# A change to a kernel

A Trainium2 kernel in raw Bass. Each change is traced through the code before it is run; then its result is given, and at the end why.

## The inputs

The reference program's inputs, by name, type and shape:

~~~text
x: float32 [4, 256, 128]
ctx_1024: float32 [4, 1601, 128]
mask_Bx1xSxS2_if1: int32 [4, 1, 256, 1601]
L0_xattn_Wqkv: float32 [384, 128]
L0_xattn_Wout: float32 [128, 128]
L0_xattn_b_out: float32 [128]
L0_xattn_Wgate: float32 [128, 128]
L0_xattn_b_gate: float32 [128]
L0_xattn_gamma: float32 [128]
L0_xattn_beta: float32 [128]
L0_ffn_weight: float32 [128, 128]
L0_ffn_aux_weight1: float32 [128, 128]
L0_ffn_aux_weight2: float32 [128, 128]
L0_ffn_bias: float32 [128]
L1_xattn_wq: float32 [128, 128]
L1_xattn_bq: float32 [128]
L1_xattn_wk: float32 [128, 128]
L1_xattn_bk: float32 [128]
L1_xattn_wv: float32 [128, 128]
L1_xattn_bv: float32 [128]
L1_xattn_wo: float32 [128, 128]
L1_xattn_bo: float32 [128]
L1_ffn_gate_W: float32 [128, 8]
L1_ffn_gate_b: float32 [8]
L1_ffn_expert_W: float32 [8, 128, 128]
L1_ffn_expert_b: float32 [8, 128]
~~~

## The kernel

This version passes the check below. Parts that the changes do not touch are left out, as marked.

~~~python
from contextlib import ExitStack, contextmanager
import concourse.bass as bass
from concourse import mybir
import numpy as np
NB, SQ, SK, D = 4, 256, 1601, 128
H, HD = 16, 8
E = 8
NT = NB * SQ
KT = (SK + 127) // 128
LAST = SK - 128 * (KT - 1)
SKP = 128 * KT
HG = 4
NG = H // HG
# ... lines 14 to 34 left out
def stage(nc, G, carried=()):
    used = list(carried)
    def sem(name):
        used.append(nc.alloc_semaphore(name=name))
        return used[-1]
    G["sem"] = sem
    yield
    nc.clear_and_free_semaphores(used)
    nc.all_engine_barrier()
CHUNKS = [(0, 4), (4, 7), (7, 10), (10, KT)]
NC = len(CHUNKS)
CHUNK_KEYS = [(128 * t0, min(128 * t1, SK)) for t0, t1 in CHUNKS]
class KeyInputs:
    def __init__(self, nc, G, ctx):
        def sb(name, shape):
            return ctx.enter_context(nc.sbuf_tensor(name, shape, F32))
        self.G = G
        self.tok = sb("ctx_tokens", [128, KT, D])
        self.ct = sb("ctx_turned", [128, SK])
        self.w = {n: sb(f"w_{n}", [128, 128]) for n in ("L0_wk", "L0_wk_swap", "L0_wv", "L1_wk", "L1_wv")}
        self.bk = sb("bk", [128, 1])
        tables = G["q_side"][:, 2:4].rearrange("p s h n -> p (s h n)").bitcast(F32)
        self.rc, self.rs = tables[:, 0:SK], tables[:, SK:2 * SK]
        self.tok_in, self.ct_in = ([nc.alloc_semaphore(name=f"{a}_in{n}") for n in range(NC)] for a in ("tok", "ct"))
        self.w_in, self.tables_in = (nc.alloc_semaphore(name=n) for n in ("w_in", "tables_in"))
        self.sems = [*self.tok_in, *self.ct_in, self.w_in, self.tables_in]
# ... lines 61 to 67 stand in the diff
        sp.dma_start(self.tok[:, t0:full, :],
                     self.G["ctx"][b, 128 * t0:128 * full].rearrange("(t p) d -> p t d", p=128)).then_inc(self.tok_in[n], 16)
        if t1 == KT:
            sp.dma_start(self.tok[0:LAST, KT - 1, :], self.G["ctx"][b, SK - LAST:SK]).then_inc(self.tok_in[n], 16)
    def load_turned(self, sp, b, n):
        k_0, k_1 = CHUNK_KEYS[n]
        sp.dma_start(self.ct[:, k_0:k_1], self.G["ctx_t"][b, :, k_0:k_1]).then_inc(self.ct_in[n], 16)
    def start(self, sp):
        for dst, src in self.q_loads:
            sp.dma_start(dst[:], src).then_inc(self.qw_in, 16)
        for dst, src in self.loads:
            sp.dma_start(dst[:, :], src).then_inc(self.w_in, 16)
        for n in range(NC):
            self.load_tokens(sp, 0, n)
# ... lines 82 to 87 stand in the diff
    T_BANK, K1_BANK, V0_BANK, V1_BANK = 0, 1, 2, 3
    K0_BANK, K0S_BANK = (4, 6), (5, 7)
    with ExitStack() as ctx:
        def sb(name, shape, dt=F32):
            return ctx.enter_context(nc.sbuf_tensor(name, shape, dt))
        def sem(name):
            return G["sem"](name)
        kst, qst = G["k_side"], G["q_side"]
        tok, ct, w, bk, rc, rs = inputs.tok, inputs.ct, inputs.w, inputs.bk, inputs.rc, inputs.rs
        tok_in, ct_in, w_in, tables_in, loads = inputs.tok_in, inputs.ct_in, inputs.w_in, inputs.tables_in, inputs.loads
        gb = G["gamma_beta"]
        cn = sb("ctx_normed", [128, 2, 512])
        stats = sb("row_stats", [128, KT, 6])
        mv = sb("mean_var", [128, KT, 2])
        rstd = sb("rstd", [128, KT])
        k0 = sb("k0", [128, 3, 512])
        kp0 = sb("k0_parts", [128, 2, 3, 512], BF16)
        k1 = sb("k1", [128, 2, 512])
        kp1 = sb("k1_parts", [128, 2, 3, 512], BF16)
        v0 = sb("v0", [128, 2, 4, H, VC])
        v1 = sb("v1", [128, 2, 4, H, VC])
        k0_stored, k1_stored, v0_stored, v1_stored = ([sem(f"{a}_stored{s}") for s in range(2)]
                                                      for a in ("k0", "k1", "v0", "v1"))
        (first_in, init, stats_ready, var_ready, dev_ready, rstd_ready, normed, turned, cn_ready, k1_ready, k1_taken,
         v1_ready, v1_copied, k0_ready, k0_cos, k0_sin, v0_ready, v0_copied, k0_full, hi0, rest0, mid0, lo0,
         rest1, mid1, lo1, stats_seen, rows_in,
         tokens_free, turned_free, v0_leaves, k0_leaves) = (sem(n) for n in (
            "first_in", "init", "stats_ready", "var_ready", "dev_ready", "rstd_ready", "normed", "turned", "cn_ready",
# ... lines 116 to 119 left out
        block = ctx.enter_context(nc.Block())
# ... lines 121 to 123 left out
        def _(sp):
            def chunk(b, n, is_last):
                c, s = NC * b + n, n % 2
                (t0, t1), (k_0, k_1) = CT[n], CK[n]
                if not is_last:
                    sp.wait_ge(turned, c + 1)
                    sp.sem_inc(tokens_free, 1)
                    inputs.load_tokens(sp, b + 1, n)
                sp.wait_ge(v1_copied, c + 2)
                sp.sem_inc(turned_free, 1)
                sp.dma_start(G["v_dram"][1, b, :, t0:t1], v1[:, s, 0:t1 - t0]).then_inc(v1_stored[s], 16)
                if not is_last:
                    inputs.load_turned(sp, b + 1, n)
                sp.wait_ge(v0_copied, c + 2)
                sp.sem_inc(v0_leaves, 1)
                sp.dma_start(G["v_dram"][0, b, :, t0:t1], v0[:, s, 0:t1 - t0]).then_inc(v0_stored[s], 16)
                sp.wait_ge(lo1, c + 3)
                sp.dma_start(G["k_dram"][1, b, :, :, k_0:k_1], kp1[:, s, :, 0:k_1 - k_0]).then_inc(k1_stored[s], 16)
                sp.wait_ge(lo0, c + 3)
                sp.sem_inc(k0_leaves, 1)
                sp.dma_start(G["k_dram"][0, b, :, :, k_0:k_1], kp0[:, s, :, 0:k_1 - k_0]).then_inc(k0_stored[s], 16)
            for s in range(2):
                for stored in (k0_stored, k1_stored, v0_stored, v1_stored):
                    sp.sem_inc(stored[s], 16)
# ... lines 148 to 158 stand in the diff
                    sp.wait_ge(stored[s], 16 * (NB * NC // 2 + 1))
            sp.wait_ge(rows_in, 16 * 2 * NB)
        @block.tensor
        def _(pe):
            for free in (v0_ready,):
                pe.sem_inc(free, 1)
            pe.wait_ge(w_in, 16 * len(loads))
            def turn(b, n):
                c = NC * b + n
                n = n % NC
                t0, t1 = CT[n]
                pe.wait_ge(normed, c + 1)
                if not (isinstance(c, int) and c == 0):
                    pe.wait_ge(cn_ready, c)
                for t in range(t0, t1):
                    r = rows_of(t)
                    last = pe.transpose(ps[:, T_BANK, 128 * (t - t0):128 * (t - t0) + r], tok[0:r, t, :],
                                        G["ident"][0:r, 0:r])
                last.then_inc(turned, 1)
            def key_product(bank, weights, x, width):
                return pe.matmul(ps[:, bank, 0:width], w[weights][:], x, start=True, stop=True)
            def value_product(bank, weights, x, n):
# ... lines 181 to 208 left out
        def _(act):
# ... lines 210 to 213 left out
            act.wait_ge(w_in, 16 * len(loads))
# ... lines 215 to 224 left out
            def copy_values(c, n, v, bank, ready, stored, copied):
# ... lines 226 to 228 left out
                for a0, a1 in ((t0, t1),) if t1 < KT else ((t0, t1 - 1), (t1 - 1, t1)):
                    r = rows_of(a1 - 1)
                    src = ps[0:r, bank, 128 * (a0 - t0):128 * (a1 - t0)].rearrange("p (t h d) -> p t h d", h=H, d=HD)
                    last = act.activation(v[0:r, n % 2, a0 - t0:a1 - t0, :, 0:HD], src, ACT.Copy)
# ... lines 233 to 292 left out
        def _(dve):
# ... lines 294 to 327 left out
                dve.tensor_tensor(a2, ps[:, K0S_BANK[s], 0:wd], rs[:, k_0:k_1], ALU.mult).then_inc(k0_sin, 1)
                dve.wait_ge(k0_cos, c + 1)
                dve.wait_ge(k0_sin, c + 3)
                dve.tensor_tensor(a, a, a2, ALU.add).then_inc(k0_full, 1)
                dve.wait_ge(k0_full, c + 1)
                dve.wait_ge(k0_stored[s], 16 * (NC // 2 * b + n // 2 + 1))
                dve.tensor_copy(kp0[:, s, 0, 0:wd], a).then_inc(hi0, 1)
                dve.wait_ge(hi0, c + 1)
                dve.tensor_tensor(a, a, kp0[:, s, 0, 0:wd], ALU.subtract).then_inc(rest0, 1)
                dve.wait_ge(rest0, c + 1)
                dve.tensor_copy(kp0[:, s, 1, 0:wd], a).then_inc(mid0, 1)
                if n == 0 or not is_last:
                    normalise(c + NC - 1, (n + NC - 1) % NC)
                if not is_last:
                    row_stats(b + 1, c + NC, n, True)
            dve.wait_ge(tables_in, 32)
            for n in range(NC):
                row_stats(0, n, n, False)
                if n < NC - 1:
                    normalise(n, n)
            with dve.Fori(0, NB - 1) as b:
                for n in range(NC):
# ... lines 350 to 356 stand in the diff
        sq = ctx.enter_context(nc.sbuf_tensor(f"ln_sq_{tag}", [128, NT], F32))
        rstd = ctx.enter_context(nc.sbuf_tensor(f"ln_rstd_{tag}", [128, 2 * PER], F32))
        sems = [G["sem"](f"{n}_{tag}") for n in
                ("ln_mean", "ln_centred", "ln_squared", "ln_var", "ln_dev", "ln_rstd", "ln_spread", "ln_normed")]
        mean, centred, squared, var, dev, rstd_ready, spread, normed = sems
# ... lines 362 to 367 stand in the diff
                pe.matmul(ps[:, n, :], ones_mean[:], src[:, half(n)], start=True, stop=True).then_inc(mean, 1)
            for n in range(2):
                pe.wait_ge(squared, n + 1)
                for t in range(PER * n, PER * (n + 1)):
                    last = pe.matmul(ps[:, 2 + n, t:t + 1], sq[:, 128 * t:128 * t + 128], ones_mean[:, 0:1],
                                     start=True, stop=True)
                last.then_inc(var, 1)
            for n in range(2):
                pe.wait_ge(rstd_ready, n + 1)
                for t in range(PER):
                    k = PER * n + t
                    last = pe.matmul(ps[:, 4 + n, 128 * t:128 * t + 128], rstd[:, k:k + 1].broadcast_to((128, 128)),
                                     G["ident"][:], start=True, stop=True)
                last.then_inc(spread, 1)
        @block.scalar
        def _(act):
            act.preload_act_table(ACT.Sqrt)
            for n in range(2):
                act.wait_ge(centred, n + 1)
                act.activation(sq[:, half(n)], dst[:, half(n)], ACT.Square).then_inc(squared, 1)
            for n in range(2):
                cols = slice(PER * n, PER * (n + 1))
                act.wait_ge(var, n + 1)
                act.activation(rstd[:, cols], ps[:, 2 + n, cols], ACT.Sqrt, bias=G["eps"][:, 0:1]).then_inc(dev, 1)
        @block.vector
        def _(dve):
            for n in range(2):
                dve.wait_ge(mean, n + 1)
                dve.tensor_tensor(dst[:, half(n)], src[:, half(n)], ps[:, n, :], ALU.subtract).then_inc(centred, 1)
            for n in range(2):
                cols = slice(PER * n, PER * (n + 1))
                dve.wait_ge(dev, n + 1)
                dve.reciprocal(rstd[:, cols], rstd[:, cols]).then_inc(rstd_ready, 1)
            for n in range(2):
                dve.wait_ge(spread, n + 1)
                dve.tensor_tensor(dst[:, half(n)], dst[:, half(n)], ps[:, 4 + n, :], ALU.mult).then_inc(normed, 1)
                if affine is not None:
                    dve.wait_ge(normed, n + 1)
                    dve.tensor_scalar(dst[:, half(n)], dst[:, half(n)], affine[:, 0:1], affine[:, 1:2],
                                      ALU.mult, ALU.add)
def load_fixed_rows(eng, G, slot, heads, n_heads, done):
    eng.dma_start(G["k_side"][0:BIAS_ROWS, slot, heads, :],
                  G["bias_k"].unsqueeze(1).broadcast_to((BIAS_ROWS, n_heads, SKP))).then_inc(done, 16)
    eng.dma_start(G["k_side"][SHIFT_ROW:HEAD_ROW, slot, heads, :], G["ones_rows"][:, 0:n_heads]).then_inc(done, 16)
def load_keys(sp, G, layer, b, slot, done, terms=range(len(TERMS))):
    kd = G["k_dram"][layer, b].rearrange("(h d) s k -> d s h k", d=HD)
    for n in terms:
        kpart = TERMS[n][1]
        r = HEAD_ROW + HD * n
        sp.dma_start(G["k_side"][r:r + HD, slot, :, 0:SK], kd[:, kpart, :, :]).then_inc(done, 16)
def load_queries(sp, G, layer, b, slot, done, terms=range(len(TERMS))):
    copies = 2 if layer == 0 else 1
    src = G["q_dram"][layer].rearrange("(h d) s (b n) -> d s b h n", d=HD, n=SQ)
    for n in terms:
        qpart = TERMS[n][0]
        r = HEAD_ROW + HD * n
        for s in range(copies):
# ... lines 425 to 431 stand in the diff
            return ctx.enter_context(nc.sbuf_tensor(f"{name}{layer}", shape, dt))
        def sem(name):
# ... lines 434 to 445 stand in the diff
        def _(sp):
            if layer == 1:
# ... lines 448 to 455 stand in the diff
        def _(pool):
            if layer == 0:
                pool.memset(G["q_side"][64:96, 0:2].rearrange("p s h n -> p (s h n)").bitcast(F32), 0.0)
        @block.tensor
        def _(pe):
            if layer == 0:
                pe.wait_ge(w_in, 16 * len(loads))
            for n in range(2):
                last = pe.matmul(ps[:, n, :], wq[:], xn[:, 512 * n:512 * n + 512], start=True, stop=True)
                if layer == 0:
                    last = pe.matmul(ps[:, 2 + n, :], wqs[:], xn[:, 512 * n:512 * n + 512], start=True, stop=True)
            last.then_inc(q_ready, 1)
        @block.vector
        def _(dve):
            if layer == 0:
                dve.wait_ge(w_in, 16 * len(loads))
            dve.wait_ge(q_ready, 1)
            pq = ps[:, 0:2, :].rearrange("p a (b n) -> p (a b) n", n=SQ)
            pqs = ps[:, 2:4, :].rearrange("p a (b n) -> p (a b) n", n=SQ)
            if layer == 0:
                for b in range(NB):
                    dve.tensor_tensor(q[:, b, :], pq[:, b, :], rc[:], ALU.mult).then_inc(qc, 1)
                    dve.tensor_tensor(q2[:, b, :], pqs[:, b, :], rs[:], ALU.mult).then_inc(qs, 1)
                dve.wait_ge(qc, NB)
                dve.wait_ge(qs, NB)
                dve.tensor_tensor(q[:], q[:], q2[:], ALU.add).then_inc(q_full, 1)
            else:
                dve.tensor_scalar(q[:], pq, bq[:, 0:1], float(np.float32(1.0 / np.sqrt(HD))), ALU.add, ALU.mult)\
                   .then_inc(q_full, 1)
            flat = q[:].rearrange("p b n -> p (b n)")
            dve.wait_ge(q_full, 1)
            dve.tensor_copy(qp[:, 0, :], flat).then_inc(hi, 1)
            dve.wait_ge(hi, 1)
            dve.tensor_tensor(flat, flat, qp[:, 0, :], ALU.subtract).then_inc(rest, 1)
            dve.wait_ge(rest, 1)
            dve.tensor_copy(qp[:, 1, :], flat).then_inc(mid, 1)
            dve.wait_ge(mid, 1)
            dve.tensor_tensor(qp[:, 2, :], flat, qp[:, 1, :], ALU.subtract).then_inc(lo, 1)
def attention(nc, G, layer, att):
    ps, kst, qst, checks = G["ps"], G["k_side"], G["q_side"], G["checks"]
    bias = layer == 0
    QS = 2 if bias else 1
    with ExitStack() as ctx:
        def sb(name, shape, dt=F32):
            return ctx.enter_context(nc.sbuf_tensor(f"{name}{layer}", shape, dt))
        def sem(name):
            return G["sem"](f"{name}_{layer}")
# ... lines 503 to 511 left out
        (k_in, q_in, v_in, v_tile, sampled, sample_used, max_turned, shift_ready,
         shift_in, scores_ready, probs_ready, probs_used, acc_ready, acc_copied, picked, den_ready,
         den_below, den_inside, all_inside, batch_done, init, v_slot_free, slot_free, later_in) = (sem(n) for n in (
# ... lines 515 to 518 left out
        if bias:
            gq = sb("bias_q", [BIAS_ROWS, KT, SQ], BF16)
            mask_q = sb("mask_q", [128, SK // 2 + 1], I32)
            const_in, fixed_in, odd_clear, first_rows, bias_rows, mask_in, mask_seen = (
                sem(n) for n in ("const_in", "fixed_in", "odd_clear", "first_rows", "bias_rows", "mask_in", "mask_seen"))
# ... lines 524 to 526 left out
        block = ctx.enter_context(nc.Block())
        @block.sync
        def _(sp):
            def load_v(b, slot):
                sp.dma_start(v[:, slot], G["v_dram"][layer, b]).then_inc(v_in, 16)
# ... lines 532 to 546 left out
            for dst, src in G["later" if bias else "last"].values():
                sp.dma_start(dst[:], src).then_inc(later_in, 16)
# ... lines 549 to 551 left out
            with sp.Fori(0, NB - 1) as b:
# ... lines 553 to 555 left out
                load_queries(sp, G, layer, b + 1, (b + 1) % 2, q_in)
                sp.wait_ge(k_in, 16 * len(TERMS) * (b + 1))
                load_keys(sp, G, layer, b + 1, (b + 1) % 2, k_in)
# ... lines 559 to 563 left out
            sp.wait_ge(later_in, 16 * len(G["later" if bias else "last"]))
        @block.gpsimd
        def _(pool):
            pool.memset(vfix[:].rearrange("p s h c -> p (s h c)"), 0.0).then_inc(init, 1)
            pool.memset(zeros[:], 0.0).then_inc(init, 1)
            pool.wait_ge(init, n_init)
            if bias:
                pool.memset(qst[64:96, 2:4].rearrange("p s h n -> p (s h n)").bitcast(F32), 0.0).then_inc(odd_clear, 1)
                pool.wait_ge(odd_clear, 1)
            with pool.Fori(0, NB) as b:
                with pool.Fori(0, KT // 2) as i:
                    for s in range(2):
                        pool.wait_ge(v_in, 16 * (b + 1))
                        pool.wait_ge(probs_used, NG * KT * b + NG)
                        pool.wait_ge(probs_used, NG * (KT * b + 2 * i + s) + 1)
                        pool.tensor_copy(vfix[:, s:s + 1, :, 0:VC], v[:, b % 2, bass.ds(2 * i + s, 1), :, :])\
                            .then_inc(v_tile, 1)
                pool.wait_ge(probs_used, NG * (KT * b + KT - 1))
                pool.sem_inc(v_slot_free, 1)
                pool.tensor_copy(vfix[:, 0, :, 0:VC], v[:, b % 2, KT - 1, :, :]).then_inc(v_tile, 1)
        @block.scalar
        def _(act):
            act.wait_ge(init, n_init)
            act.preload_act_table(ACT.Exp)
            act.sem_inc(probs_ready, 2)
            def exp(n, g, rows=128):
                act.wait_ge(scores_ready, n + 1 + NG)
                act.wait_ge(probs_used, n + 1)
                s = g % 2
                act.activation(p[0:rows, g, :], ps[0:rows, 2 * s:2 * s + 2, :].rearrange("p a n -> p (a n)"),
                               ACT.Exp).then_inc(probs_ready, 1)
            with act.Fori(0, NB) as b:
                with act.Fori(0, KT // 4) as i:
                    for u in range(4):
                        for g in range(NG):
                            exp(b * TB + (4 * i + u) * NG + g, g)
                for g in range(NG):
                    exp(b * TB + (KT - 1) * NG + g, g, LAST)
        @block.tensor
        def _(pe):
# ... lines 604 to 623 left out
            def turn_maxima(b):
                pe.wait_ge(sample_used, 2 * NG * (b + 1) + 2)
                for c in range(2):
                    last = pe.transpose(ps[0:H, 6, 128 * c:128 * c + 128], mx[:, c, :], G["ident"][:])
# ... lines 628 to 667 left out
            def batch(b, is_last):
# ... lines 669 to 686 left out
                for k in range(2):
                    for g in range(NG):
                        last = pe.matmul(ps[:, 6 + k, 0:SQ], G["pick"][:, k, g, :], oacc[:, g * SQ:(g + 1) * SQ],
# ... lines 690 to 700 left out
        def _(dve):
# ... lines 702 to 734 left out
            def batch(b, is_last):
# ... lines 736 to 752 left out
                dst = att[:, bass.ds(b * SQ, SQ)]
# ... lines 754 to 759 left out
                dve.tensor_tensor(dst, ps[:, 6, 0:SQ], rden[:], ALU.mult).then_inc(batch_done, 1)
                dve.wait_ge(den_inside, b + 1)
                dve.wait_ge(batch_done, b + 2)
                dve.scalar_tensor_tensor(out=inside[:], in0=dst, scalar=0.0, in1=inside[:],
                                         op0=ALU.mult, op1=ALU.is_lt).then_inc(all_inside, 1)
                dve.wait_ge(all_inside, b + 1)
                dve.tensor_reduce(checks[:, bass.ds(layer * NB + b, 1)], inside[:], AX.X, ALU.min)
# ... lines 767 to 776 left out
def decide(nc, G, layer):
    cols = (0, NB) if layer == 0 else (NB, 6 * NB)
    ps, checks = G["ps"], G["checks"]
    with ExitStack() as ctx:
        least = ctx.enter_context(nc.sbuf_tensor(f"least{layer}", [128, 1], F32))
        lowest = ctx.enter_context(nc.sbuf_tensor(f"lowest{layer}", [1, 1], F32))
        least_ready, turned, lowest_ready = (G["sem"](f"{n}{layer}") for n in ("least_ready", "least_turned", "lowest_ready"))
        block = ctx.enter_context(nc.Block())
        @block.tensor
        def _(pe):
            pe.wait_ge(least_ready, 1)
            pe.transpose(ps[0:1, 0, 0:128], least[:], G["ident"][:]).then_inc(turned, 1)
        @block.vector
        def _(dve):
            dve.tensor_reduce(least[:], checks[:, cols[0]:cols[1]], AX.X, ALU.min).then_inc(least_ready, 1)
            dve.wait_ge(turned, 1)
            dve.tensor_reduce(lowest[:], ps[0:1, 0, 0:128], AX.X, ALU.min).then_inc(lowest_ready, 1)
            dve.wait_ge(lowest_ready, 1)
            dve.tensor_scalar(G["redo"][:], lowest[:], 0.5, None, ALU.is_lt)
def attention_full_maximum(nc, G, layer, att):
    ps = G["ps"]
    bias = layer == 0
    QS = 2 if bias else 1
    with ExitStack() as ctx:
        def sb(name, shape, dt=F32):
            return ctx.enter_context(nc.sbuf_tensor(f"{name}_redo{layer}", shape, dt))
        def sem(name):
            return G["sem"](f"{name}_redo_{layer}")
        kst, qst = G["k_side"], G["q_side"]
# ... lines 806 to 814 left out
        (const_in, k_in, q_in, v_in, v_tile, zero_rows, max_ready, max_done, max_turned, shift_hi, shift_ready,
         shift_in, scores_ready, probs_ready, probs_masked, probs_used, acc_ready, acc_copied, picked, den_ready,
         batch_done, init, v_slot_free, sides_ready, scratch_free) = (sem(n) for n in (
# ... lines 818 to 820 left out
        if bias:
            gq = sb("bias_q", [BIAS_ROWS, KT, SQ], BF16)
            bias_rows = sem("bias_rows")
        else:
# ... lines 825 to 832 left out
            one_ready, vsum_turned, vsum_ready = sem("one_ready"), sem("vsum_turned"), sem("vsum_ready")
            ones_mean = G["ones_mean"]
            mask_in, mask_ready, any_ready, none_ready, neg_ready, neg_done, any_turned, any_bc, num_ready, den_fixed, num_fixed = (
                sem(n) for n in ("mask_in", "mask_ready", "any_ready", "none_ready", "neg_ready", "neg_done",
# ... lines 837 to 839 left out
        block = ctx.enter_context(nc.Block())
        @block.sync
        def _(sp):
            with sp.If(sp.value_load(G["redo"][0:1, 0:1], min_val=0, max_val=1) > 0):
# ... lines 844 to 846 left out
                def load_k(b, slot):
                    kd = G["k_dram"][layer, b].rearrange("(h d) s k -> d s h k", d=HD)
# ... lines 849 to 851 left out
                def batch(b, prefetch):
                    sp.wait_ge(batch_done, b + 1)
                    for n, (qpart, _) in enumerate(TERMS):
                        r = HEAD_ROW + HD * n
                        for s in range(QS):
                            src = G["q_dram"][layer].rearrange("(h d) s (b n) -> d s b h n", d=HD, n=SQ)[:, qpart, b]
                            sp.dma_start(qst[r:r + HD, s, :, :], src).then_inc(q_in, 16)
                    sp.dma_start(v[:, 0:KT - 1], G["v_dram"][layer, b][:, 0:KT - 1]).then_inc(v_in, 16)
                    sp.dma_start(v[0:LAST, KT - 1], G["v_dram"][layer, b][0:LAST, KT - 1]).then_inc(v_in, 16)
# ... lines 861 to 878 left out
        def _(pool):
            with pool.If(pool.value_load(G["redo"][0:1, 0:1], min_val=0, max_val=1) > 0):
                pool.memset(vfix[:].rearrange("p s h c -> p (s h c)"), 0.0).then_inc(init, 1)
                pool.memset(zeros[:], 0.0).then_inc(init, 1)
                pool.wait_ge(init, n_init)
                with pool.Fori(0, NB) as b:
                    with pool.Fori(0, KT // 2) as i:
                        for s in range(2):
                            pool.wait_ge(v_in, 32 * (b + 1))
                            pool.wait_ge(probs_used, NG * KT * b + NG)
                            pool.wait_ge(probs_used, NG * (KT * b + 2 * i + s) + 1)
                            pool.tensor_copy(vfix[:, s:s + 1, :, 0:VC], v[:, bass.ds(2 * i + s, 1), :, :])\
                                .then_inc(v_tile, 1)
                    pool.wait_ge(probs_used, NG * (KT * b + KT - 1))
                    pool.sem_inc(v_slot_free, 1)
                    pool.tensor_copy(vfix[0:LAST, 0, :, 0:VC], v[0:LAST, KT - 1, :, :]).then_inc(v_tile, 1)
        @block.scalar
        def _(act):
            with act.If(act.value_load(G["redo"][0:1, 0:1], min_val=0, max_val=1) > 0):
                act.wait_ge(init, n_init)
                act.preload_act_table(ACT.Exp)
                act.sem_inc(probs_ready, 2)
                def exp(n, g, rows=128):
                    act.wait_ge(scores_ready, n + 1 + NG)
                    act.wait_ge(probs_used, n + 1)
                    s = g % 2
                    act.activation(p[0:rows, g, :], ps[0:rows, 2 * s:2 * s + 2, :].rearrange("p a n -> p (a n)"),
                                   ACT.Exp).then_inc(probs_ready, 1)
                with act.Fori(0, NB) as b:
                    with act.Fori(0, KT - 1) as t:
                        for g in range(NG):
                            exp(b * TB + t * NG + g, g)
                    for g in range(NG):
                        exp(b * TB + (KT - 1) * NG + g, g, LAST)
                    act.wait_ge(acc_ready, b + 1)
                    act.activation(oacc[:], ps[:, ACC:ACC + 2, :].rearrange("p a n -> p (a n)"), ACT.Copy)\
                        .then_inc(acc_copied, 1)
        @block.tensor
        def _(pe):
            with pe.If(pe.value_load(G["redo"][0:1, 0:1], min_val=0, max_val=1) > 0):
# ... lines 919 to 921 left out
                def row_maxima(b):
# ... lines 923 to 937 left out
                    for c in range(2):
                        last = pe.transpose(ps[0:H + 1, 0, 128 * c:128 * c + 128], mx[:, c, :], G["ident"][:])
# ... lines 940 to 964 left out
                with pe.Fori(0, NB) as b:
# ... lines 966 to 1001 left out
                    for k in range(2):
                        for g in range(NG):
                            last = pe.matmul(ps[:, 6 + k, 0:SQ], G["pick"][:, k, g, :], oacc[:, g * SQ:(g + 1) * SQ],
# ... lines 1005 to 1017 left out
        def _(dve):
            with dve.If(dve.value_load(G["redo"][0:1, 0:1], min_val=0, max_val=1) > 0):
# ... lines 1020 to 1026 left out
                with dve.Fori(0, NB) as b:
# ... lines 1028 to 1089 left out
                    dst = att[:, bass.ds(b * SQ, SQ)]
                    if bias:
                        dve.reciprocal(rden[:], ps[:, 7, 0:SQ]).then_inc(den_ready, 1)
                        dve.wait_ge(den_ready, b + 1)
                        dve.tensor_tensor(dst, ps[:, 6, 0:SQ], rden[:], ALU.mult).then_inc(batch_done, 1)
                    else:
# ... lines 1096 to 1106 left out
                        dve.tensor_tensor(dst, num[:], rden[:], ALU.mult).then_inc(batch_done, 1)
def halves(t):
    return [t[:, NT // 2 * n:NT // 2 * (n + 1)] for n in range(2)]
def gate_output(nc, G, x, xn, att):
    ps = G["ps"]
    with ExitStack() as ctx:
        o = ctx.enter_context(nc.sbuf_tensor("attended", [128, NT], F32))
        g = ctx.enter_context(nc.sbuf_tensor("gate", [128, NT], F32))
        w, bb = G["later"]["w_out_gate"][0], G["later"]["b_out_gate"][0]
        hb = ctx.enter_context(nc.sbuf_tensor("half_b_gate", [128, 1], F32))
        o_ps, o_ready, z_ps, hb_ready, tanh_ready, diff, gated, plus = (
            G["sem"](n) for n in
            ("o_ps", "o_ready", "z_ps", "hb_ready", "tanh_ready", "diff_ready", "gated", "residual_added"))
        block = ctx.enter_context(nc.Block())
        H2 = range(2)
        (xh, xnh, ah, oh, gh) = (halves(t) for t in (x, xn, att, o, g))
        @block.tensor
        def _(pe):
            for n in H2:
                pe.matmul(ps[:, n, :], w[:, 0, :], ah[n], start=True, stop=True).then_inc(o_ps, 1)
            for n in H2:
                pe.wait_ge(o_ready, n + 1)
                pe.matmul(ps[:, 2 + n, :], w[:, 1, :], oh[n], start=True, stop=True).then_inc(z_ps, 1)
        @block.scalar
        def _(act):
            act.preload_act_table(ACT.Tanh)
            for n in H2:
                act.wait_ge(o_ps, n + 1)
                act.activation(oh[n], ps[:, n, :], ACT.Identity, bias=bb[:, 0:1]).then_inc(o_ready, 1)
            act.wait_ge(hb_ready, 1)
            for n in H2:
                act.wait_ge(z_ps, n + 1)
                act.activation(gh[n], ps[:, 2 + n, :], ACT.Tanh, bias=hb[:, 0:1], scale=0.5).then_inc(tanh_ready, 1)
        @block.vector
        def _(dve):
            dve.tensor_tensor(x[:], x[:], xn[:], ALU.add).then_inc(plus, 1)
            dve.tensor_scalar(hb[:], bb[:, 1:2], 0.5, None, ALU.mult).then_inc(hb_ready, 1)
            for n in H2:
                dve.wait_ge(o_ready, n + 1)
                dve.wait_ge(z_ps, n + 1)
                dve.tensor_tensor(oh[n], oh[n], xnh[n], ALU.subtract).then_inc(diff, 1)
            for n in H2:
                dve.wait_ge(tanh_ready, n + 1)
                dve.wait_ge(diff, n + 1)
                dve.scalar_tensor_tensor(out=oh[n], in0=gh[n], scalar=1.0, in1=oh[n], op0=ALU.add, op1=ALU.mult)\
                   .then_inc(gated, 1)
                dve.wait_ge(gated, n + 1)
                dve.wait_ge(plus, 1)
                dve.scalar_tensor_tensor(out=xh[n], in0=oh[n], scalar=0.5, in1=xh[n], op0=ALU.mult, op1=ALU.add)
def three_linear_tanh(nc, G, x, xn):
    ps = G["ps"]
    with ExitStack() as ctx:
        h = [ctx.enter_context(nc.sbuf_tensor(f"hidden{n}", [128, NT], F32)) for n in range(3)]
        w, bb = G["later"]["w_ffn"][0], G["later"]["b_ffn"][0]
        prod, hidden0, hidden1, tanh_done = (G["sem"](n) for n in ("prod", "hidden0", "hidden1", "tanh"))
        block = ctx.enter_context(nc.Block())
        hidden = (hidden0, hidden1)
        src, hh, xh = [halves(xn)] + [halves(t) for t in h[:2]], [halves(t) for t in h], halves(x)
        @block.gpsimd
        def _(pool):
            for s in range(0, 4, 2):
                pool.memset(G["q_side"][0:HEAD_ROW, s].rearrange("p h n -> p (h n)").bitcast(F32), 0.0)
        @block.tensor
        def _(pe):
            for k in range(3):
                for n in range(2):
                    if k:
                        pe.wait_ge(hidden[n], k)
                    pe.matmul(ps[:, 2 * k + n, :], w[:, k, :], src[k][n], start=True, stop=True).then_inc(prod, 1)
        @block.scalar
        def _(act):
            act.preload_act_table(ACT.Tanh)
            for k in range(2):
                act.wait_ge(prod, 2 * k + 1)
                act.activation(hh[k][0], ps[:, 2 * k, :], ACT.Copy).then_inc(hidden0, 1)
            for n in range(2):
                act.wait_ge(prod, 5 + n)
                act.activation(hh[2][n], ps[:, 4 + n, :], ACT.Tanh, bias=bb[:, 0:1]).then_inc(tanh_done, 1)
        @block.vector
        def _(dve):
            for k in range(2):
                dve.wait_ge(prod, 2 * k + 2)
                dve.tensor_copy(hh[k][1], ps[:, 2 * k + 1, :]).then_inc(hidden1, 1)
            for n in range(2):
                dve.wait_ge(tanh_done, n + 1)
                dve.tensor_tensor(xh[n], xh[n], hh[2][n], ALU.add)
def project_output(nc, G, x, att):
    ps = G["ps"]
    with ExitStack() as ctx:
        w, bb = G["last"]["w_o1"][0], G["last"]["b_vo"][0]
        v_full, prod, added = (G["sem"](n) for n in ("v_full", "o1_ps", "added"))
        block = ctx.enter_context(nc.Block())
        ah, xh = halves(att), halves(x)
        @block.tensor
        def _(pe):
            for n in range(2):
                pe.wait_ge(v_full, n + 1)
                pe.matmul(ps[:, n, :], w[:], ah[n], start=True, stop=True).then_inc(prod, 1)
        @block.vector
        def _(dve):
            for n in range(2):
                dve.tensor_scalar(ah[n], ah[n], bb[:, 0:1], None, ALU.add).then_inc(v_full, 1)
            for n in range(2):
                dve.wait_ge(prod, n + 1)
                dve.scalar_tensor_tensor(out=xh[n], in0=ps[:, n, :], scalar=bb[:, 1:2], in1=xh[n],
                                         op0=ALU.add, op1=ALU.add)
def experts(nc, G, x, xn, ew):
    ps = G["ps"]
    TT = NT // 128
    with ExitStack() as ctx:
        def sb(name, shape, dt=F32):
            return ctx.enter_context(nc.sbuf_tensor(name, shape, dt))
        def sem(name):
            return G["sem"](name)
        gw, gb, eb, tri = (G["last"][n][0] for n in ("gate_w", "gate_b", "expert_b", "lower_index"))
        s = sb("gate_scores", [128, TT, E])
        top = sb("gate_top", [128, TT])
# ... lines 1224 to 1229 left out
        comb_t = sb("comb_t", [E, NT])
        y = sb("y", [128, TT, 128])
        weighted_y = sb("weighted_y", [128, 2, E, D])
        base = sb("base", [128, 2, D])
        gs_ps, ct_ps, ct_sb, yp, yd, base_ready, weighted, biased, done, out_sem = (sem(n) for n in (
            "gate_ps", "comb_turned", "comb_t_ready", "expert_ps", "expert_used", "base_ready", "weighted",
            "gate_biased", "y_done", "out_done"))
        step = sem("gate_step")
        exp_ready = sem("gate_exp")
        block = ctx.enter_context(nc.Block())
        @block.sync
        def _(sp):
            for t in range(TT):
                sp.wait_ge(done, t + 1)
                sp.dma_start(G["out"][128 * t:128 * t + 128], y[:, t, :]).then_inc(out_sem, 16)
            sp.wait_ge(out_sem, 16 * TT)
        @block.tensor
        def _(pe):
            for t in range(TT):
                last = pe.matmul(ps[:, 0, E * t:E * t + E], xn[:, 128 * t:128 * t + 128], gw[:], start=True, stop=True)
            last.then_inc(gs_ps, 1)
            pe.wait_ge(step, 14)
            for t in range(TT):
                last = pe.transpose(ps[0:E, 1 + t // 4, t % 4 * 128:t % 4 * 128 + 128], comb[:, t, :], G["ident"][:])
            last.then_inc(ct_ps, 1)
            pe.wait_ge(ct_sb, 1)
            for t in range(TT):
# ... lines 1257 to 1260 left out
                for n in range(2):
                    last = pe.matmul(ps[:, 4 + 2 * k + n, :], xn[:, 128 * t:128 * t + 128],
                                     ew[:, 4 * D * n:4 * D * n + 4 * D], start=True, stop=True)
                base_ps = ps[:, 3 * (1 - k), 0:128]
                pe.matmul(base_ps, x[:, 128 * t:128 * t + 128], G["ident"][:], start=True, stop=False)
                pe.matmul(base_ps, comb_t[:, 128 * t:128 * t + 128], eb[:], start=False, stop=True).then_inc(yp, 1)
        @block.scalar
        def _(act):
            act.wait_ge(step, 3)
            act.activation(pr[:], s[:], ACT.Exp).then_inc(exp_ready, 1)
            for t in range(TT):
                act.wait_ge(yp, t + 1)
                if t >= 2:
                    act.wait_ge(done, t - 1)
                act.activation(base[:, t % 2, :], ps[:, 3 * (1 - t % 2), 0:D], ACT.Copy).then_inc(base_ready, 1)
# ... lines 1276 to 1329 left out
                dve.wait_ge(base_ready, t + 1)
                dve.tensor_tensor(yt, yt, base[:, k, :], ALU.add).then_inc(done, 1)
def program(nc, G):
    with ExitStack() as ctx:
        def sb(name, shape, dt=F32):
            return ctx.enter_context(nc.sbuf_tensor(name, shape, dt))
        G["ps"] = ctx.enter_context(nc.psum_tensor("ps", [128, 8, 512], F32))
        G["ones_mean"] = sb("ones_mean", [128, 128])
        G["ones_row"] = sb("ones_row", [1, 128])
        G["eps"] = sb("eps", [128, 1])
        ident, pick, x, xn, att = (sb("ident", [128, 128]), sb("pick", [128, 2, NG, 128]), sb("x", [128, NT]),
                                   sb("xn", [128, NT]), sb("att", [128, NT]))
        gb0 = sb("gamma_beta", [128, 2])
        G["k_side"] = sb("k_side", [ROWS, 2, H, SKP], BF16)
        G["q_side"] = sb("q_side", [ROWS, 4, H, SQ], BF16)
        G["checks"] = sb("checks", [128, 6 * NB])
        G["redo"] = sb("redo", [1, 1], I32)
        G["ident"], G["pick"], G["gamma_beta"] = ident, pick, gb0
        key_memory = ctx.enter_context(ExitStack())
        inputs = KeyInputs(nc, G, key_memory)
        with stage(nc, G):
            loaded = G["sem"]("loaded")
# ... lines 1352 to 1361 stand in the diff
                    dve.memset(G["ones_row"][:], 1.0)
                    dve.memset(G["eps"][:], 1e-5)
# ... lines 1364 to 1373 stand in the diff
        G["later"] = {n: (sb(n, G[src].shape), G[src]) for n, src in (
            ("w_out_gate", "L0_w_out_gate"), ("b_out_gate", "L0_b_out_gate"), ("w_ffn", "L0_ffn"),
            ("b_ffn", "L0_ffn_bias"), ("wq1", "L1_wq"), ("bq1", "L1_bq"))}
        run(attention, 0, att)
        run(decide, 0)
        run(attention_full_maximum, 0, att)
        run(gate_output, x, xn, att)
# ... lines 1381 to 1387 stand in the diff
            "expert_b": (sb("expert_b", [E, 128]), G["expert_b"]), "lower_index": (sb("lower_index", [128, E, E]), G["lower_index"]),
            "expert_w": (xn, G["expert_w"].rearrange("p e d -> p (e d)"))}
        run(attention, 1, att)
        run(decide, 1)
        run(attention_full_maximum, 1, att)
        run(project_output, x, att)
        run(layer_norm_x, "e", x, att)
        run(experts, x, att, xn)
def shape_constants():
    def bf16(a):
        bits = a.astype(np.float32).view(np.uint32)
        near = (bits + 0x7FFF + (bits >> 16 & 1)) >> 16
        return near.astype(np.uint16), a - (near << 16).view(np.float32)
    def parts(a):
        hi, rest = bf16(a.astype(np.float32))
        mid, rest = bf16(rest)
        return hi, mid, bf16(rest)[0]
    def resize(n):
        at = (np.arange(n) + 0.5) * BASIS / n - 0.5
        w = np.maximum(0.0, 1.0 - np.abs(at[:, None] - np.arange(BASIS)[None, :]))
        return w / w.sum(1, keepdims=True)
    pos = np.arange(BASIS)
    dist = np.abs(pos[:, None] - pos[None, :])
    base = np.exp(-dist * 0.1) - dist * 0.05
# ... lines 1412 to 1430 left out
    pick = np.zeros((128, 2, NG, 128), np.float32)
    for g in range(NG):
        for j in range(HG):
            for d in range(HD):
                pick[32 * j + d, 0, g, (HG * g + j) * HD + d] = 1.0
                pick[32 * j + HD, 1, g, (HG * g + j) * HD + d] = 1.0
    lower = (np.arange(E)[None, :] < np.arange(E)[:, None]).astype(np.float32)
    return {
        "k_cos": cos.astype(np.float32), "k_sin": sin.astype(np.float32),
        "q_cos": (cos[:, :SQ] * scale).astype(np.float32), "q_sin": (sin[:, :SQ] * scale).astype(np.float32),
        "bias_q": bias_q, "bias_k": bias_k, "ones_rows": bf16(np.ones((2, H, SKP)))[0], "zero_row": np.zeros((1, H, SQ), np.uint16),
        "ident_in": np.eye(128, dtype=np.float32), "pick_in": pick,
        "lower_index": np.ascontiguousarray(np.broadcast_to(lower, (128, E, E))),
    }
def lay_out(v):
# ... lines 1446 to 1448 left out
    return {
        "x_t": v["x"].reshape(NT, D).T, "ctx": v["ctx_1024"], "ctx_t": v["ctx_1024"].transpose(0, 2, 1),
# ... lines 1451 to 1453 left out
        "L0_gb": np.concatenate([col(v["L0_xattn_gamma"]), col(v["L0_xattn_beta"])], 1),
# ... lines 1455 to 1464 left out
def kernel(**inputs):
    import concourse.bacc as bacc
    from concourse.bass_utils import run_bass_kernel_spmd
    values = {k: np.asarray(a) for k, a in inputs.items()}
    arrays = {k: np.ascontiguousarray(a) for k, a in {**lay_out(values), **shape_constants()}.items()}
    nc = bacc.Bacc("TRN2", target_bir_lowering=False, num_devices=1)
    G = {k: nc.dram_tensor(f"in_{k}", a.shape, mybir.dt.from_np(a.dtype), kind="ExternalInput").ap()
         for k, a in arrays.items()}
    for k in ("bias_q", "bias_k", "ones_rows", "zero_row"):
        G[k] = G[k].bitcast(BF16)
    G["out"] = nc.dram_tensor("out", (NT, D), F32, kind="ExternalOutput").ap()
    G["k_dram"] = nc.dram_tensor("k_scratch", (2, NB, 128, 3, SK), BF16).ap()
    G["q_dram"] = nc.dram_tensor("q_scratch", (2, 128, 3, NT), BF16).ap()
# ... lines 1478 to 1481 left out
~~~

## The check

Each version is built for the chip and then run in the instruction-level simulator with its race detector on. The run must end, and the outputs must be finite and agree with the reference within bounds. A version can fail by a data race, a semaphore race, a deadlock, NaN or inf, wrong values, a read of memory that it has not written, or a refusal by the build. The simulator fills memory that was never written with NaN and refuses most reads of bytes that still belong to an earlier tile. The race detector takes semaphore waits and drains, with what follows from them, as order. Queue order serves between TensorE's matmuls and transposes, except in the row-tile case below; on another engine it does not order a compute instruction's write after an earlier compute instruction's read, whatever the distance. It also counts as data races, when nothing orders them, two engines on one PSUM bank and 32-partition quadrant, reads included; two matmuls from different row tiles of one tiling mode into one bank and quadrant; and two Pool instructions in which different Q7 cores both read or both write the same 16 partitions, the cores being counted from each operand's start partition. A wait on an engine's compute instruction covers its earlier compute instructions. Most reads of SBUF or PSUM bytes last written under another tensor's name are refused, padding included.

## Change 1, to the kernel above

~~~diff
--- before.py
+++ after.py
@@ -61,7 +61,10 @@
         self.loads = [(self.w[n], G[n]) for n in self.w] + [(self.bk, G["L1_bk"])]
         self.q_loads = [(sb(f"{n}_in_place", G[n].shape), G[n]) for n in ("L0_wq", "L0_wq_swap", "q_cos", "q_sin")]
         self.qw_in = nc.alloc_semaphore(name="qw_in")
-        self.sems.append(self.qw_in)
+        self.q_parts = G["k_side"][:, 1, 0:3, 0:NT]
+        self.q_stored = nc.alloc_semaphore(name="q_stored0")
+        self.pick_in = nc.alloc_semaphore(name="pick_in")
+        self.sems += [self.qw_in, self.pick_in, self.q_stored]
     def load_tokens(self, sp, b, n):
         t0, t1 = CHUNKS[n]
         full = t1 if t1 < KT else KT - 1
@@ -82,6 +85,7 @@
             self.load_turned(sp, 0, n)
         for dst, src in ((self.rc, self.G["k_cos"]), (self.rs, self.G["k_sin"])):
             sp.dma_start(dst, src).then_inc(self.tables_in, 16)
+        sp.dma_start(self.G["pick"][:], self.G["pick_in"]).then_inc(self.pick_in, 16)
 def prepare_keys(nc, G, inputs):
     ps = G["ps"]
     CT, CK = CHUNKS, CHUNK_KEYS
@@ -148,11 +152,13 @@
             with sp.Fori(0, NB - 1) as b:
                 for n in range(NC):
                     chunk(b, n, False)
+            sp.wait_ge(inputs.q_stored, 16)
             for n in range(NC):
                 terms = range(2 * n, min(2 * n + 2, len(TERMS)))
                 load_keys(sp, G, 0, 0, 0, first_in, terms)
                 load_queries(sp, G, 0, 0, 0, first_in, terms)
                 chunk(NB - 1, n, True)
+            sp.wait_ge(inputs.pick_in, 16)
             sp.wait_ge(first_in, 16 * (3 * len(TERMS) + 1))
             for s in range(2):
                 for stored in (k0_stored, k1_stored, v0_stored, v1_stored):
@@ -350,7 +356,7 @@
                     chunk(b, n, False)
             for n in range(NC):
                 chunk(NB - 1, n, True)
-def layer_norm_x(nc, G, tag, src, dst, affine=None):
+def layer_norm_x(nc, G, tag, src, dst, affine=None, load_ahead=None):
     ps, ones_mean = G["ps"], G["ones_mean"]
     HALF, PER = NT // 2, NT // 256
     with ExitStack() as ctx:
@@ -362,6 +368,10 @@
         block = ctx.enter_context(nc.Block())
         def half(n):
             return slice(HALF * n, HALF * (n + 1))
+        @block.sync
+        def _(sp):
+            if load_ahead is not None:
+                load_ahead(sp)
         @block.tensor
         def _(pe):
             for n in range(2):
@@ -425,7 +435,7 @@
             sp.dma_start(G["q_side"][r:r + HD, 2 * slot + s, :, :], src[:, qpart, b]).then_inc(done, 16)
     if 0 in terms:
         sp.dma_start(G["q_side"][SHIFT_ROW:SHIFT_ROW + 1, 2 * slot, :, :], G["zero_row"]).then_inc(done, 16)
-def prepare_queries(nc, G, layer, xn, loads, w_in):
+def prepare_queries(nc, G, layer, xn, loads, inputs=None):
     ps = G["ps"]
     with ExitStack() as ctx:
         def sb(name, shape, dt=F32):
@@ -434,12 +444,13 @@
             return G["sem"](f"{name}{layer}")
         q = sb("q_full", [128, NB, SQ])
         q2 = sb("q_rot", [128, NB, SQ])
-        qp = sb("q_parts", [128, 3, NT], BF16)
-        q_ready, qc, qs, q_full, hi, rest, mid, lo, stored, first_in = (sem(n) for n in
-            ("q_ready", "q_cos", "q_sin", "q_fulls", "q_hi", "q_rest", "q_mid", "q_lo", "q_stored", "first_in"))
+        q_ready, qc, qs, q_full, hi, rest, mid, lo, first_in = (sem(n) for n in
+            ("q_ready", "q_cos", "q_sin", "q_fulls", "q_hi", "q_rest", "q_mid", "q_lo", "first_in"))
         if layer == 0:
+            qp, stored, w_in = inputs.q_parts, inputs.q_stored, inputs.qw_in
             wq, wqs, rc, rs = (dst for dst, _ in loads)
         else:
+            qp, stored = sb("q_parts", [128, 3, NT], BF16), sem("q_stored")
             wq, bq = (dst for dst, _ in loads)
         block = ctx.enter_context(nc.Block())
         @block.sync
@@ -448,8 +459,8 @@
                 load_keys(sp, G, 1, 0, 0, first_in)
             sp.wait_ge(lo, 1)
             sp.dma_start(G["q_dram"][layer], qp[:]).then_inc(stored, 16)
-            sp.wait_ge(stored, 16)
             if layer == 1:
+                sp.wait_ge(stored, 16)
                 load_queries(sp, G, 1, 0, 0, first_in)
                 sp.wait_ge(first_in, 16 * (2 * len(TERMS) + 1))
         @block.gpsimd
@@ -1352,10 +1363,9 @@
             with nc.Block() as block:
                 @block.sync
                 def _(sp):
-                    for dst, src in ((x, G["x_t"]), (ident, G["ident_in"]), (gb0, G["L0_gb"]), (pick, G["pick_in"])):
+                    for dst, src in ((x, G["x_t"]), (ident, G["ident_in"]), (gb0, G["L0_gb"])):
                         sp.dma_start(dst[:], src).then_inc(loaded, 16)
-                    inputs.start(sp)
-                    sp.wait_ge(loaded, 64)
+                    sp.wait_ge(loaded, 48)
                 @block.vector
                 def _(dve):
                     dve.memset(G["ones_mean"][:], 1.0 / D)
@@ -1364,10 +1374,10 @@
         def run(part, *args):
             with stage(nc, G):
                 part(nc, G, *args)
-        run(layer_norm_x, "a", x, xn)
+        run(layer_norm_x, "a", x, xn, None, inputs.start)
         with nc.sbuf_tensor("q_input", [128, NT], F32) as xq:
             run(layer_norm_x, "b", xn, xq, gb0)
-            run(prepare_queries, 0, xq, inputs.q_loads, inputs.qw_in)
+            run(prepare_queries, 0, xq, inputs.q_loads, inputs)
         with stage(nc, G, inputs.sems):
             prepare_keys(nc, G, inputs)
         key_memory.close()
@@ -1381,7 +1391,7 @@
         run(layer_norm_x, "c", x, xn)
         run(three_linear_tanh, x, xn)
         run(layer_norm_x, "d", x, xn)
-        run(prepare_queries, 1, xn, [G["later"]["wq1"], G["later"]["bq1"]], None)
+        run(prepare_queries, 1, xn, [G["later"]["wq1"], G["later"]["bq1"]])
         G["last"] = {
             "w_o1": (sb("w_o1", [128, 128]), G["L1_wo"]), "b_vo": (sb("b_vo", [128, 2]), G["L1_bvo"]),
             "gate_w": (sb("gate_w", [128, E]), G["gate_w"]), "gate_b": (sb("gate_b", [128, E]), G["gate_b"].broadcast_to((128, E))),
~~~

### Trace

1. Hunks in order.
- `KeyInputs`: `q_parts = G["k_side"][:, 1, 0:3, 0:NT]`. `q_stored` and `pick_in` are allocated and join `sems`.
- `start`: a last DMA fills `pick` on `pick_in`.
- `prepare_keys` sync: waits on `q_stored` 16 and `pick_in` 16.
- `layer_norm_x`: new argument `load_ahead`, new sync body.
- `prepare_queries`: argument `inputs`. Layer 0 takes `qp`, `stored`, `w_in` from it; the layer 0 wait on `stored` goes.
- `program`: `pick` leaves the first loads, the wait becomes 48, `inputs.start` moves to layer norm "a", and the calls are adjusted.

2. Construction order. `KeyInputs` reads `G["k_side"]` and, later, `G["pick"]`. `program` sets `G["k_side"] = sb("k_side", [ROWS, 2, H, SKP], BF16)` and `G["ident"], G["pick"], G["gamma_beta"] = ...` before `inputs = KeyInputs(...)`. Both names exist in time. `pick_in` is a key of `shape_constants`, so the DRAM source exists, and the destination is [128, 2, 4, 128] like the array.

3. Does the view have 128 partitions? `ROWS` is in unprinted lines. `q_side` has the same `ROWS`, and its view `tables` gives `rs[:, k_0:k_1]`, multiplied with `ps[:, K0S_BANK[s], 0:wd]`, which has 128 partitions. So ROWS is 128. Heads 0:3 lie within H = 16, and columns 0:1024 within SKP = 128 * 13 = 1664. The view is [128, 3, 1024] BF16, the shape of the old `q_parts`.

4. Legality. `dve.tensor_copy(qp[:, 0, :], flat)` writes 1024 contiguous BF16 values in SBUF at head 0, `qp[:, 1, :]` at head 1, and `qp[:, 2, :]` at head 2. The partition comes from dim 0 and later steps stay in the row, as the Trainium skill's SBUF page requires. The subtract reads `flat` and `qp[:, 0, :]`, both from partition 0. The DMA source `qp[:]` has 2048-byte runs, few enough descriptors. The destination `q_dram[0]` is [128, 3, 1024]. Shapes agree.

5. First stage. The loads are x, ident and gb0: 3 * 16 = 48, which equals `sp.wait_ge(loaded, 48)`. Layer norm "a" reads x, ident, ones_mean and eps, all written before the barrier. `pick` is not read there.

6. Layer norm "a". `run(layer_norm_x, "a", x, xn, None, inputs.start)` binds `affine=None` and `load_ahead=inputs.start`. SP issues the DMAs. Their destinations are `key_memory` tensors, `q_side` slots 2:4 and `pick`. The stage's own tensors `ln_sq_a` and `ln_rstd_a` are separate allocations, since `key_memory` stays open until after `prepare_keys`. The stage clears only semaphores in its own `used`; those of `inputs` are outside it. For other tags the sync body is empty and adds no instruction.

7. Could a consumer read a late load? `q_loads` has four DMAs on `qw_in`. TensorE and VectorE both do `wait_ge(w_in, 16 * len(loads))` in layer 0, with `w_in = inputs.qw_in` and len 4, so 64 is full completion of all four. Keys: TensorE and ScalarE wait on `inputs.w_in`, VectorE on `tables_in` 32. The token waits are in lines not shown, but their semaphores and counts do not change. `start` still comes before them, with the added `pick` DMA last.

8. Layer 1 names. `w_in` is now local and assigned only in the layer 0 branch. Its uses in the tensor and vector bodies stand under `if layer == 0`, so layer 1 never evaluates it. `qp` and `stored` get values in both branches. Layer 1 keeps `sp.wait_ge(stored, 16)` before `load_queries`.

9. The removed wait. In layer 0 SP waits `lo` >= 1, which covers the earlier VectorE writes, issues the store and ends the block with it in flight. Who can touch its source? `q_parts` is in `k_side`, permanently allocated, so no new tensor reuses those bytes; `xq` may be freed, but the DMA does not read it. Neither `q_full` nor `q_rot` is its source.

10. Who reads `q_dram[0]`? The first reader is `load_queries(sp, G, 0, 0, 0, first_in, terms)` in the last batch of `prepare_keys`. At n = 0, terms are 0 and 1; n = 1 gives 2 and 3. SP performs `sp.wait_ge(inputs.q_stored, 16)` just before this loop, so even n = 0 follows it. The DMA page says a full 16 means all data landed, and one DMA alone increments this semaphore. The DRAM dependency closes. Later reads in `attention` follow that wait and the barrier.

11. Who writes `k_side` slot 1, heads 0:3, between issue and wait? Printed writers: `load_keys(sp, G, 0, 0, 0, ...)` writes slot 0 and comes after the wait. `load_fixed_rows` is a candidate: `rows_in` is awaited at 16 * 2 * NB = 128, meaning eight DMAs, or four calls of the function, and its call lies in lines not shown. A slot 1 call there would race with the store and with the VectorE parts if nothing orders it. The count NB with 16 heads fits a share of four heads per batch for one slot, and the first loads use slot 0. `attention` has a separate `fixed_in` semaphore, which fits slot 1 being filled there. This is inference, and the hidden call cannot be settled. `kst` is also bound in `prepare_keys`, with no printed use.

12. Does the temporary data in slot 1 harm later reads? Batch 1 loads its head rows over columns 0:SK by `load_keys(..., b + 1, (b + 1) % 2, k_in)`. Fixed rows must be written after, in `attention` on the reading of step 11. Bytes formerly unwritten would now hold finite parts under the same tensor name, which adds no refusal. The store finished before those writes, through the SP wait and the stage barrier.

13. Semaphore clearing. `stage(nc, G, inputs.sems)` clears `q_stored` and `pick_in` at the end of `prepare_keys`. SP waits for both full values before its block ends, so no increment is outstanding. `q_stored` gets 16 once and `pick_in` 16 once; no loop repeats either. Neither wait can hang: the store depends on `lo`, issued in a finished earlier block.

14. `pick` readers: the printed ones are `attention` and `attention_full_maximum`, both after `sp.wait_ge(inputs.pick_in, 16)` and the barrier. Space falls by 6 KiB in `prepare_queries` layer 0. Three persistent semaphores are added and one stage semaphore goes.

15. Weighing. The riskiest new access is the store from `k_side` slot 1 left in flight; `sp.wait_ge(inputs.q_stored, 16)` closes it against `load_queries` and every later stage. The leftover doubt is the unseen fixed-row load during `prepare_keys`, a data race if it touched slot 1. The printed evidence points to slot 0, so the version is expected to pass.

Verdict before the run: it passes the check (chance of passing: 83 in 100).

### Result

The version passed the check.

## Why change 1 passed

A near version was refused by the build:

~~~text
AssertionError: ran out of SBUF while allocating tensor v0 (dt.float32[128, 2, 4, 16, 9]); need 4608B, have 3424B (base=225920, top=229344)
  line 1489, in kernel: program(nc, G)
  line 1382, in program: prepare_keys(nc, G, inputs)
  line 111, in prepare_keys: v0 = sb("v0", [128, 2, 4, H, VC])
  line 96, in sb: return ctx.enter_context(nc.sbuf_tensor(name, shape, dt))
~~~

From that version to this one:

~~~diff
--- before.py
+++ after.py
@@ -62,5 +62,5 @@
         self.q_loads = [(sb(f"{n}_in_place", G[n].shape), G[n]) for n in ("L0_wq", "L0_wq_swap", "q_cos", "q_sin")]
         self.qw_in = nc.alloc_semaphore(name="qw_in")
-        self.q_parts = ctx.enter_context(nc.sbuf_tensor("q_parts0", [128, 3, NT], BF16))
+        self.q_parts = G["k_side"][:, 1, 0:3, 0:NT]
         self.q_stored = nc.alloc_semaphore(name="q_stored0")
         self.pick_in = nc.alloc_semaphore(name="pick_in")
~~~

The place where the near version runs out is SBUF during `prepare_keys`. `q_parts` must outlive `prepare_queries`, because layer 0 no longer waits for its store there. The near version gave it its own tensor in `key_memory`: 3 * 1024 * 2 = 6144 bytes per partition, still held while `prepare_keys` allocates. The message reports 4608B needed for `v0` and 3424B left. `self.q_parts = G["k_side"][:, 1, 0:3, 0:NT]` takes no new bytes. By the message's figures that leaves 3424 + 6144 = 9568B before `v0`, and `v0` and `v1` take 9216B, with 352B over. The deciding rule, that a held tensor counts against the space, comes from the message.

Borrowing slot 1 is safe in the printed lines. `k_side` stays allocated, the store waits on `lo`, and `sp.wait_ge(inputs.q_stored, 16)` stands before the first `load_queries` from `q_dram` and before the stage clears the semaphore. The DMA page says that the full 16 means that all data has landed. The printed loads there go to slot 0. The call of `load_fixed_rows` is left out; the clean run reports no race with it.

On a chip. No chip run of this version is shown, and a pass in the simulator leaves that open.

The trace in hindsight. The forecast was right. Steps 9 and 10 closed the ordering risk: the source stays allocated, and the `q_stored` wait precedes the first read. The space question that the near version exposes was not closed. Step 14 says only "Space falls by 6 KiB in `prepare_queries` layer 0", which is true, but does not consider `prepare_keys`, where a separate 6144-byte tensor does not fit.

Step 14 is false in "Three persistent semaphores are added": there are two, `q_stored` and `pick_in`, as `qw_in` already existed. Step 11 rested on left-out lines and a guess about the fixed rows' slot; the pass shows no race there in the simulator. Step 7 left the token waits to unseen lines, and the pass shows no fault from them.

To carry over. When a change lets a DMA outlive its stage, check that the source stays allocated and that a full completion wait precedes the first reader. Then count the source's bytes in every later stage that still holds it, and where it borrows another buffer, check that buffer's writers up to the wait.
